# A change to a kernel

A Trainium2 kernel in raw Bass. Each change is traced through the code before it is run; then its result is given, and at the end why.

## The inputs

The reference program's inputs, by name, type and shape:

~~~text
x: float32 [16, 512, 128]
adj: int32 [16, 512, 512]
L0_gnn_W: float32 [128, 128]
L0_gnn_a: float32 [1, 256]
L1_gnn_W: float32 [128, 128]
L1_gnn_a: float32 [256, 1]
L2_gnn_W_w: float32 [128, 128]
L2_gnn_W_b: float32 [128]
L2_gnn_ai_w: float32 [1, 128]
L2_gnn_ai_b: float32 [1]
L2_gnn_aj_w: float32 [1, 128]
L2_gnn_aj_b: float32 [1]
L3_gnn_adj: float32 [1]
L3_gnn_weight: float32 [4, 128, 128]
L3_gnn_bias: float32 [128]
~~~

## The kernel

This version passes the check below. Parts that the changes do not touch are left out, as marked.

~~~python
from contextlib import ExitStack
import concourse.bass as bass
from concourse import mybir
F32 = mybir.dt.float32
BF16 = mybir.dt.bfloat16
I32 = mybir.dt.int32
ALU = mybir.AluOpType
ACT = mybir.ActivationFunctionType
AX = mybir.AxisListType
P = 128
G = 16
N = 512
D = 128
C = N // P
REL = 4
EPS = 1e-5
SLOPE = 0.2
FLOOR = 1e-30
TINY = 1e-37
LAYERS = 3
S1, S2 = 129, 130
FIRST, ALL_STEPS = -4, 2 + G * (LAYERS + 1)
LAST_ATTENTION, ATTENTION_END = G * LAYERS - 4, G * LAYERS + 3
R_EIGHTY, EXPONENT, BIAS, Z, RZ, ABOVE, BELOW, HINGE, WEIGHT = range(9)
LOWEST, BIG = -430.0, 3e38
class Item:
    def __init__(self, l, g, r):
        self.l, self.g, self.r, self.b, self.m = l, g, r % 4, r % 2, g % 8
        self.done = g + (G * l + 1)
        self.of_layer = g + 1
def item(n):
    return Item(n // G, n % G, n % G) if n >= 0 else None
def build(nc, x, adj, adj_rows, w_in, w_out, a_in, b2, ab2, w3, b3, out):
    ctx = ExitStack()
    with ctx:
        def sb(name, shape, dt=F32):
            return ctx.enter_context(nc.sbuf_tensor(name, shape, dt))
        def pb(name, shape, dt=F32):
            return ctx.enter_context(nc.psum_tensor(name, shape, dt))
        sems = {}
        def sem(name):
            if name not in sems:
                sems[name] = ctx.enter_context(nc.semaphore(name))
            return sems[name]
        X = sb("X", [P, G, C, D])
        MT = sb("MT", [P, G, C, N], BF16)
# ... lines 47 to 56 left out
        h_scaled = sb("h_scaled", [P, 2, C, 132])
# ... lines 58 to 64 left out
        PT = sb("PT", [P, 2, C, N])
# ... lines 66 to 77 left out
        rstd = sb("rstd", [P, 2, C])
        neg_mean = sb("neg_mean", [P, 2, C])
        offset = sb("offset", [P, 2, C])
        elu_low_arg = sb("elu_low_arg", [P, C, D])
        split = sb("split", [P, 4, 3, C, D], BF16)
        rest = sb("rest", [P, 2, C, D])
        ident = sb("ident", [P, P])
        ones_bf = sb("ones_bf", [P, 1], BF16)
        col_sum = sb("col_sum", [P, 2, C])
        flag_own = sb("flag_own", [P, 2])
        neg_half = sb("neg_half", [P, C])
        eps_tile = sb("eps_tile", [P, C])
        minus_one = sb("minus_one", [P, C])
        minus_half = sb("minus_half", [P, 1])
        wx = sb("wx", [P, 3, 130])
        w_back = sb("w_back", [P, 3, D])
        a_cols = sb("a_cols", [P, 3, 2])
        w_rel = sb("w_rel", [P, REL, D])
        bias2 = sb("bias2", [P, 130])
        bias2_hi = sb("bias2_hi", [P, 130], BF16)
        bias2_mid = sb("bias2_mid", [P, 130], BF16)
        bias2_rest = sb("bias2_rest", [P, 130])
        bias2_parts = sb("bias2_parts", [P, 130], BF16)
        rank_one = sb("rank_one", [P, 2, P], BF16)
        bias2_col = sb("bias2_col", [P, 1])
        bias3 = sb("bias3", [P, D])
        ab2_sb = sb("ab2_sb", [P, 2])
        shift_k = sb("shift_k", [P, 5])
        b2_a = sb("b2_a", [P, 2])
        floor_col = sb("floor_col", [P, 1])
        minus_full = sb("minus_full", [P, G, C])
        big_col = sb("big_col", [P, G, C])
        flag_int = sb("flag_int", [P, 1], I32)
        xT_ps = pb("xT_ps", [P, N])
        h_ps = pb("h_ps", [P, 2, 512])
        rows_ps = pb("rows_ps", [P, N])
        o_ps = [pb(f"o_ps{b}", [P, C, 256]) for b in range(2)]
        h_all_ps = h_ps[:, :, 0:260].rearrange("p k (c w) -> p k c w", c=2)
        smax_ps, h_mean_ps = h_ps[:, 0, 260:260 + P], h_ps[:, 1, 260:260 + D]
        def h_chunk_ps(c, width):
            return h_ps[:, c // 2, (c % 2) * 130:(c % 2) * 130 + width]
        sums_ps = (xT_ps, rows_ps)
        block = ctx.enter_context(nc.Block())
        def halves_of(chunks):
            return chunks.rearrange("p (k c) w -> p k c w", k=2)
        def pipeline(slot, begin, end, items):
            for n in range(begin, end):
                slot(lambda k, n=n: item(n + k) if n + k < items else None, n)
        def last_layers(attention_slot, relation_slot):
            def slot(at, n):
                if n < ATTENTION_END:
                    attention_slot(lambda k: at(k) if at(k) and at(k).l < LAYERS else None, n)
                relation_slot(lambda k: at(k) if at(k) and at(k).l == LAYERS else None, n)
            return slot
        def halves(it):
            return it.of_layer + (G if it.l == 2 else 0)
        def settle(eng):
            eng.wait_ge(sem("ready"), 1)
        def not_binary(eng):
            eng.wait_ge(sem("flag"), 1)
            return eng.value_load(flag_int[0:1, 0:1], min_val=0, max_val=1) > 0
        @block.sync
        def _(sp):
            def load_x(it):
                sp.dma_start(X[:, it.g, :, :], x[it.g, :, :, :]).then_inc(sem(f"x_in{it.g}"), 16)
            for n in range(G):
                if n >= 2:
                    sp.wait_ge(sem(f"mask_in{n - 2}"), 16)
                load_x(item(n))
            sp.dma_start(w_rel[:, :, :], w3.rearrange("r d o -> d r o")).then_inc(sem("w_late"), 16)
            sp.dma_start(bias3[:, :], b3.partition_broadcast(P)).then_inc(sem("w_late"), 16)
            with sp.If(not_binary(sp)):
                sp.wait_ge(sem("out"), 16 * G)
                with sp.Fori(0, G) as g:
                    settle(sp)
                    sp.wait_ge(sem("re_adj_free"), g + 1)
                    sp.dma_start(adj_in[:, :, :], adj[g, :, :, :]).then_inc(sem("re_in"), 16)
                    sp.dma_start(X[:, g, :, :], x[g, :, :, :]).then_inc(sem("re_in"), 16)
                    sp.wait_ge(sem("re_x"), g * (LAYERS + 1) + (LAYERS + 1))
                    sp.dma_start(out[g, :, :, :], X[:, g, :, :]).then_inc(sem("re_out"), 16)
                sp.wait_ge(sem("re_out"), 16 * G)
        W_IN, B_IN = 16 * 3, 16 * 3
        @block.gpsimd
        def _(pool):
            pool.memset(ident[:], 0.0).then_inc(sem("ident_zero"), 1)
            pool.wait_ge(sem("ident_zero"), 1)
            pool.affine_select(out=ident[:], in_=ident[:], compare_op=ALU.not_equal, fill=1.0, base=0,
                               pattern=[[-1, P]], channel_multiplier=1).then_inc(sem("ident"), 1)
            pool.memset(neg_half[:], -0.5)
            pool.memset(eps_tile[:], EPS)
            pool.memset(minus_one[:], -1.0).then_inc(sem("pool_const"), 1)
            pool.wait_ge(sem("pool_const"), 1)
            def load_mask(it):
                pool.dma_start(MT[:, it.g, :, :], adj[it.g, :, :, :]).then_inc(sem(f"mask_in{it.g}"), 16)
            def mean(it):
                if it.l == 2:
                    if it.g >= 2:
                        pool.wait_ge(sem("y_lin"), it.of_layer - 2)
                elif it.g >= 2:
                    pool.wait_ge(sem("residual"), it.done - 2)
                pool.wait_ge(sem("h_mean"), halves(it))
                if it.l == 0:
                    pool.wait_ge(sem("empty_row"), it.of_layer)
                pool.tensor_tensor(mean_term[:, it.b, :, :],
                                   h_mean[:, it.m, :].unsqueeze(1).broadcast_to([P, C, D]),
                                   empty_row[:, it.g, :].unsqueeze(2).broadcast_to([P, C, D]),
                                   ALU.mult).then_inc(sem("mean_raw"), 1)
            def add_residual(it):
                if it.g >= 2:
                    pool.wait_ge(sem("y_sum"), it.done - 2)
                pool.wait_ge(sem(f"x_in{it.g}"), 16)
                pool.wait_ge(sem("mean_raw"), it.done)
                pool.tensor_tensor(residual[:, it.b, :, :], X[:, it.g, :, :], mean_term[:, it.b, :, :],
                                   ALU.add).then_inc(sem("residual"), 1)
            def scale_h(it):
                if it.l == 1:
                    pool.wait_ge(sem("rz_col"), it.of_layer)
                    by, first = col_tmp[:, it.b, RZ, :], 1
                else:
                    pool.wait_ge(sem("factors"), halves(it))
                    by, first = factors[:, it.b, 2, :], 0
                if it.l > 0 or it.g >= 2:
                    pool.wait_ge(sem("att"), it.done - 2)
                pool.tensor_tensor(h_scaled[:, it.b, :, first:1 + D], hx[:, it.r, :, first:1 + D],
                                   by.unsqueeze(2).broadcast_to([P, C, 1 + D - first]),
                                   ALU.mult).then_inc(sem("h_scaled"), 1)
            def find_rstd(it):
                pool.wait_ge(sem("mean_var"), it.done)
                pool.tensor_tensor(var_eps[:, it.b, :], mean_var[:, it.b, :, 1], eps_tile[:], ALU.add)\
                    .then_inc(sem("var_eps"), 1)
                pool.wait_ge(sem("var_eps"), it.done)
                pool.tensor_tensor(rstd[:, it.b, :], var_eps[:, it.b, :], neg_half[:], ALU.pow)\
                    .then_inc(sem("rstd"), 1)
            def find_offset(it):
                pool.tensor_tensor(neg_mean[:, it.b, :], mean_var[:, it.b, :, 0], minus_one[:], ALU.mult)\
                    .then_inc(sem("neg_mean"), 1)
                pool.wait_ge(sem("rstd"), it.done)
                pool.wait_ge(sem("neg_mean"), it.done)
                pool.tensor_tensor(offset[:, it.b, :], neg_mean[:, it.b, :], rstd[:, it.b, :], ALU.mult)\
                    .then_inc(sem("offset"), 1)
            def elu_low(it):
                pool.wait_ge(sem("elu_exp"), it.done - G)
                pool.tensor_tensor(elu_exp[:, :, :], elu_exp[:, :, :], X[:, it.g, :, :], ALU.add)\
                    .then_inc(sem("elu_low"), 1)
            def attention_slot(at, n):
                if at(8) and at(8).l == 0:
                    load_mask(at(8))
                if at(1) and at(1).l != 1:
                    scale_h(at(1))
                if at(-1) and at(-1).l == 1:
                    elu_low(at(-1))
                if at(-1) and at(-1).l == 0:
                    mean(at(-1))
                    add_residual(at(-1))
                if at(1) and at(1).l == 2:
                    mean(at(1))
                if at(-1) and at(-1).l == 2:
                    elu_low(at(-1))
                if at(-2):
                    find_rstd(at(-2))
                    find_offset(at(-2))
                if at(1) and at(1).l == 1:
                    scale_h(at(1))
            def relation_slot(at, n):
                if at(1):
                    it = at(1)
                    pool.wait_ge(sem("y_sum"), it.done - 2)
                    pool.wait_ge(sem("x_new"), it.done - G)
                    pool.tensor_tensor(residual[:, it.b, :, :], X[:, it.g, :, :],
                                       bias3[:, :].unsqueeze(1).broadcast_to([P, C, D]),
                                       ALU.add).then_inc(sem("residual"), 1)
                if at(-1):
                    find_rstd(at(-1))
                    find_offset(at(-1))
# ... lines 252 to 304 left out
            for g in range(8 + FIRST):
                load_mask(item(g))
            pipeline(attention_slot, FIRST, LAST_ATTENTION, G * LAYERS)
            pool.wait_ge(sem("w_late"), 32)
            pipeline(last_layers(attention_slot, relation_slot), LAST_ATTENTION, ALL_STEPS, G * (LAYERS + 1))
            with pool.If(not_binary(pool)):
                redo()
        @block.tensor
        def _(pe):
            pe.wait_ge(sem("w_in"), W_IN)
            for l in range(LAYERS):
                last = pe.matmul(xT_ps[:, 2 * l:2 * l + 2], w_back[:, l, :], a_cols[:, l, :], start=True, stop=True)
            last.then_inc(sem("wa_ps"), 1)
            pe.wait_ge(sem("ident"), 1)
            pe.wait_ge(sem("wa"), 1)
            pe.wait_ge(sem("ones"), 1)
            def transpose_x(rows):
                for c in range(C):
                    last = pe.transpose(xT_ps[:, c * P:(c + 1) * P], rows[:, c, :], ident[:])
                return last
            def next_transpose(it):
                if it.l > 0 or it.g >= 1:
                    pe.wait_ge(sem("xT"), it.done - 1)
                if it.l == 0:
                    pe.wait_ge(sem(f"x_in{it.g}"), 16)
                else:
                    pe.wait_ge(sem("x_new"), it.done - G)
                transpose_x(X[:, it.g, :, :]).then_inc(sem("xT_ps"), 1)
            def project_layer(l, b):
                for c in range(C):
                    last = pe.matmul(h_chunk_ps(c, 130), xT[:, b, c * P:(c + 1) * P], wx[:, l, :],
                                     start=True, stop=(l != 2))
                    if l == 2:
                        last = pe.matmul(h_chunk_ps(c, 130), rank_one[0:65, 0, :], bias2_parts[0:65, :],
                                         start=False, stop=True)
                if l in (0, 2):
                    last = pe.matmul(h_mean_ps, x_sum[:, b:b + 1].broadcast_to([P, P]), wx[:, l, 0:D],
                                     start=True, stop=(l != 2))
                    if l == 2:
                        last = pe.matmul(h_mean_ps, rank_one[0:65, 1, :], bias2_parts[0:65, 0:D],
                                         start=False, stop=True)
                return last
            def project(it):
                pe.wait_ge(sem("xT"), it.done)
                if it.l > 0 or it.g >= 1:
                    pe.wait_ge(sem("hx"), it.done - 1)
                    pe.wait_ge(sem("smax"), it.done - 1)
                if it.l == 2 and it.g == 0:
                    pe.wait_ge(sem("bias2_parts"), 1)
                last = project_layer(it.l, it.b)
                last.then_inc(sem("h_ps"), 1)
            def spread_max(it):
                pe.wait_ge(sem("smax_own"), it.done)
                pe.transpose(smax_ps, smax_own[:, it.b:it.b + 1].broadcast_to([P, P]), ident[:])\
                    .then_inc(sem("smax_ps"), 1)
            def spread_rows(it):
                if it.l == 1:
                    pe.wait_ge(sem("below"), it.of_layer)
                else:
                    pe.wait_ge(sem("factors"), halves(it))
                last = item(it.done - 2)
                if last and last.l == 1:
                    pe.wait_ge(sem("edge_lin"), last.of_layer * C)
                elif last:
                    pe.wait_ge(sem("PT"), last.done * C)
                for c in range(C):
                    col = col_tmp[:, it.b, BELOW, c:c + 1] if it.l == 1 else factors[:, it.b, 0, c:c + 1]
                    last = pe.transpose(rows_ps[:, c * P:(c + 1) * P], col.broadcast_to([P, P]), ident[:])
                last.then_inc(sem("rows_ps"), 1)
            def attend(it):
                pe.wait_ge(sem("PT"), it.done * C)
                pe.wait_ge(sem("h_scaled"), it.done)
                if it.done > 2 and item(it.done - 3).l == 0:
                    pe.wait_ge(sem("y_sum"), it.done - 2)
                first = 1 if it.l == 1 else 0
                for ic in range(C):
                    for jc in range(C):
                        last = pe.matmul(o_ps[it.b][:, ic, first:1 + D], PT[:, it.b, jc, ic * P:(ic + 1) * P],
                                         h_scaled[:, it.b, jc, first:1 + D], start=(jc == 0), stop=(jc == C - 1))
                last.then_inc(sem("att"), 1)
            def attention_slot(at, n):
                if at(1):
                    spread_rows(at(1))
                if at(2):
                    spread_max(at(2))
                if n == G + 2:
                    pe.wait_ge(sem("flag_own"), 1)
                    pe.wait_ge(sem("xT"), at(3).done)
                    pe.transpose(xT_ps[:, 0:P], flag_own[:, 0:1].broadcast_to([P, P]), ident[:])\
                        .then_inc(sem("flag_ps"), 1)
                    pe.wait_ge(sem("flag_max"), 1)
                if at(4):
                    next_transpose(at(4))
                if at(3):
                    project(at(3))
                if n == -1:
                    pe.wait_ge(sem("b_in"), B_IN)
                    pe.matmul(o_ps[1][:, 0, 0:2], bias2_col[:, 0:1].broadcast_to([P, P]), a_cols[:, 2, :],
                              start=True, stop=True).then_inc(sem("b2_ps"), 1)
                if at(0):
                    attend(at(0))
            def gather(it):
                pe.wait_ge(sem("split"), it.of_layer)
                if it.g == 0:
                    pe.wait_ge(sem("xT"), G * LAYERS)
                elif it.g == 1:
                    pe.wait_ge(sem("PT"), G * LAYERS * C)
                else:
                    pe.wait_ge(sem("sum_taken"), it.of_layer - 2)
                for jc in range(C):
                    for part in range(3):
                        last = pe.matmul(sums_ps[it.b][:], split[:, it.r, part, jc, :], MT[:, it.g, jc, :],
                                         start=(jc == 0 and part == 0), stop=(jc == C - 1 and part == 2))
                last.then_inc(sem("sums"), 1)
            def project_sum(it):
                pe.wait_ge(sem("sum_taken"), it.of_layer)
                if it.g < 2:
                    pe.wait_ge(sem("y_lin"), G - 1 + it.g)
                else:
                    pe.wait_ge(sem("y_sum"), it.done - 2)
                for c in range(C):
                    last = pe.matmul(o_ps[it.b][:, c, 1:1 + D], xT[:, it.b, c * P:(c + 1) * P], w_rel[:, 0, :],
                                     start=True, stop=True)
                last.then_inc(sem("att"), 1)
            def relation_slot(at, n):
                if at(1):
                    gather(at(1))
                if at(0):
                    project_sum(at(0))
            def redo():
                with pe.Fori(0, G) as g:
                    for l in range(LAYERS):
                        k = g * LAYERS + (l + 1)
                        pe.wait_ge(sem("re_x_cur"), g * (LAYERS + 1) + (l + 1))
                        transpose_x(x_cur).then_inc(sem("re_xT_ps"), 1)
                        pe.wait_ge(sem("re_xT"), g * (LAYERS + 1) + (l + 1))
                        last = project_layer(l, 0)
                        last.then_inc(sem("re_h_ps"), 1)
                        pe.wait_ge(sem("re_own"), k)
# ... lines 444 to 483 left out
        def _(act):
# ... lines 485 to 494 left out
            act.wait_ge(sem("ones"), 1)
            def take_xT(it):
                act.wait_ge(sem("xT_ps"), it.done)
                if it.l > 0 or it.g >= 2:
                    act.wait_ge(sem("h_ps"), it.done - 2)
                extra = dict(accum_out=x_sum[:, it.b:it.b + 1]) if it.l in (0, 2) else {}
                act.activation(xT[:, it.b, :], xT_ps[:], ACT.Copy, **extra).then_inc(sem("xT"), 1)
            def take_h(it):
                act.wait_ge(sem("h_ps"), it.done)
                if it.l in (0, 2):
                    if it.l > 0 or it.g >= 8:
                        act.wait_ge(sem("mean_raw"), halves(it) - 8)
                    act.activation(h_mean[:, it.m, :], h_mean_ps, ACT.Copy,
                                   scale=1.0 / N).then_inc(sem("h_mean"), 1)
                act.copy(halves_of(hx[:, it.r, :, 1:131]), h_all_ps).then_inc(sem("hx"), 1)
            def node_factors(it):
                act.wait_ge(sem("smax"), it.done)
                act.activation(shifts[:, it.b, :], shift_k[:, 0:3], ACT.Copy, scale=smax[:, it.b:it.b + 1])\
                    .then_inc(sem("shifts"), 1)
                act.wait_ge(sem("shifts"), halves(it))
                if it.l > 0 or it.g >= 2:
                    act.wait_ge(sem("PT"), (it.done - 2) * C)
                    act.wait_ge(sem("h_scaled"), it.done - 2)
                raw = factors_raw[:, it.b, :, :]
                act.activation(raw[:, 0, :], hx[:, it.r, :, S1], ACT.Relu, scale=1 - SLOPE,
                               bias=shifts[:, it.b, 0:1])
                act.activation(raw[:, 1, :], hx[:, it.r, :, S2], ACT.Exp, scale=1 - SLOPE,
                               bias=shifts[:, it.b, 1:2])
                act.activation(raw[:, 2, :], hx[:, it.r, :, S2], ACT.Exp, scale=SLOPE,
                               bias=shifts[:, it.b, 2:3]).then_inc(sem("factors_raw"), 1)
                act.wait_ge(sem("factors_raw"), halves(it))
                act.activation(factors[:, it.b, 0, :], raw[:, 0, :], ACT.Exp, scale=-1.0)
                act.activation(factors[:, it.b, 1:3, :], raw[:, 1:3, :], ACT.Identity, bias=floor_col[:, 0:1])\
                    .then_inc(sem("factors"), 1)
            def column_hinge(it):
                act.wait_ge(sem("above"), it.of_layer)
                act.activation(col_tmp[:, it.b, HINGE, :], col_tmp[:, it.b, ABOVE, :], ACT.Exp, scale=SLOPE - 1)\
                    .then_inc(sem("hinge"), 1)
            def take_rows(it):
                act.wait_ge(sem("rows_ps"), it.done)
                if it.g >= 1:
                    act.wait_ge(sem("edge_lin"), (it.of_layer - 1) * C)
                act.activation(q_rows[:, :], rows_ps[:], ACT.Exp, scale=SLOPE)
                act.activation(rows_ps[:], rows_ps[:], ACT.Exp).then_inc(sem("rows_taken"), 1)
            def elu(it):
                if it.l > 1 or it.g >= 1:
                    act.wait_ge(sem("elu_exp"), it.done - (G + 1))
                if it.l == 1:
                    act.wait_ge(sem("att"), it.done)
                    lin_ps = o_ps[it.b][:, :, 1:1 + D]
                    act.activation(elu_low_arg[:, :, :], lin_ps, ACT.Relu, scale=-1.0)\
                        .then_inc(sem("elu_low_arg"), 1)
                else:
                    act.wait_ge(sem("y_lin"), it.of_layer)
                    act.activation(elu_low_arg[:, :, :], lin[:, it.b, :, :], ACT.Relu, scale=-1.0)\
                        .then_inc(sem("elu_low_arg"), 1)
                if it.done > G + 1:
                    act.wait_ge(sem("y_sum"), it.done - 1)
                act.wait_ge(sem("elu_low_arg"), it.done - G)
                act.activation(elu_exp[:, :, :], elu_low_arg[:, :, :], ACT.Exp, scale=-1.0)\
                    .then_inc(sem("elu_exp"), 1)
            def normalize(b, g, offset_sem, done, name):
                act.wait_ge(offset_sem, done)
                for c in range(C):
                    last = act.activation(X[:, g, c, :], y[:, b, c, :], ACT.Identity, bias=offset[:, b, c:c + 1],
                                          scale=rstd[:, b, c:c + 1])
                last.then_inc(sem(name), 1)
            def take_norm(it):
                normalize(it.b, it.g, sem("offset"), it.done, "x_new")
            def flag(it):
                act.wait_ge(sem(f"mask_in{it.g}"), 16)
                if it.g >= 1:
                    act.wait_ge(sem("flag_sum"), it.of_layer - 1)
                act.activation(square_out[:, :], MT[:, it.g, :, :].rearrange("p c i -> p (c i)"), ACT.Square,
                               bias=minus_half[:, 0:1], accum_out=flag_sum[:, it.g, :])\
                    .then_inc(sem("flag_sum"), 1)
            def attention_slot(at, n):
                if at(1) and at(1).l == 1:
                    take_rows(at(1))
                if at(-1) and at(-1).l == 1:
                    elu(at(-1))
                if at(2) and at(2).l in (0, 2):
                    node_factors(at(2))
                if at(2) and at(2).l == 1:
                    column_hinge(at(2))
                if at(-1) and at(-1).l == 2:
                    elu(at(-1))
                if at(-3) and at(-3).l != 1:
                    take_norm(at(-3))
                if at(-2) and at(-2).l == 1:
                    take_norm(at(-2))
                if at(3):
                    take_h(at(3))
                if at(4):
                    take_xT(at(4))
                if n == -1:
                    act.wait_ge(sem("b2_ps"), 1)
                    act.copy(b2_a[:, :], o_ps[1][:, 0, 0:2]).then_inc(sem("b2_a"), 1)
                if at(0) and at(0).l == 0:
                    flag(at(0))
            def relation_slot(at, n):
                if at(3):
                    it = at(3)
                    act.wait_ge(sem("split_rest"), it.of_layer)
                    act.copy(split[:, it.r, 1, :, :], rest[:, it.b, :, :]).then_inc(sem("split_mid"), 1)
                if at(4):
                    it = at(4)
                    act.wait_ge(sem("x_new"), it.done - G)
                    if it.g >= 4:
                        act.wait_ge(sem("sums"), it.of_layer - 4)
                    act.copy(split[:, it.r, 0, :, :], X[:, it.g, :, :]).then_inc(sem("split_hi"), 1)
                if at(1):
                    it = at(1)
                    act.wait_ge(sem("sums"), it.of_layer)
                    if it.g >= 2:
                        act.wait_ge(sem("att"), it.done - 2)
                    act.copy(xT[:, it.b, :], sums_ps[it.b][:]).then_inc(sem("sum_taken"), 1)
                if at(-2):
                    it = at(-2)
                    take_norm(it)
                    act.wait_ge(sem("x_new"), it.done)
                    act.dma_start(out[it.g, :, :, :], X[:, it.g, :, :]).then_inc(sem("out"), 16)
            def redo():
                with act.Fori(0, G) as g:
                    for l in range(LAYERS):
                        k = g * LAYERS + (l + 1)
                        act.wait_ge(sem("re_xT_ps"), g * (LAYERS + 1) + (l + 1))
                        act.activation(xT[:, 0, :], xT_ps[:], ACT.Copy, accum_out=x_sum[:, 0:1])\
                            .then_inc(sem("re_xT"), 1)
                        act.wait_ge(sem("re_h_ps"), k)
                        if l != 1:
                            act.activation(h_mean[:, 0, :], h_mean_ps, ACT.Copy,
                                           scale=1.0 / N).then_inc(sem("re_h_mean"), 1)
                        act.copy(halves_of(hx[:, 0, :, 1:131]), h_all_ps).then_inc(sem("re_hx"), 1)
                        act.wait_ge(sem("re_smax"), k)
                        k0 = 3 if l == 1 else 0
                        act.activation(shifts[:, 0, 0:3 if l != 1 else 2], shift_k[:, k0:5 if l == 1 else 3], ACT.Copy,
                                       scale=smax[:, 0:1]).then_inc(sem("re_shifts"), 1)
                        act.wait_ge(sem("re_shifts"), k)
                        if l == 1:
                            act.activation(col_tmp[:, 0, EXPONENT, :], hx[:, 0, :, S2], ACT.Relu, scale=1 - SLOPE,
                                           bias=shifts[:, 0, 0:1]).then_inc(sem("re_terms"), 1)
                            act.wait_ge(sem("re_rows"), k)
                            act.activation(q_rows[:, :], rows_ps[:], ACT.Copy, scale=SLOPE)\
                                .then_inc(sem("re_rows_taken"), 1)
                            for c in range(C):
                                act.wait_ge(sem("re_edge_lin"), g * C + (c + 1))
                                act.activation(edge[:, c, :], edge[:, c, :], ACT.Exp, bias=col_tmp[:, 0, BIAS, c:c + 1],
                                               scale=col_full[:, 0, c:c + 1]).then_inc(sem("re_edge"), 1)
                        else:
                            raw = factors_raw[:, 0, :, :]
                            act.activation(raw[:, 0, :], hx[:, 0, :, S1], ACT.Relu, scale=1 - SLOPE,
                                           bias=shifts[:, 0, 0:1])
                            act.activation(raw[:, 1, :], hx[:, 0, :, S2], ACT.Exp, scale=1 - SLOPE,
                                           bias=shifts[:, 0, 1:2])
                            act.activation(raw[:, 2, :], hx[:, 0, :, S2], ACT.Exp, scale=SLOPE,
                                           bias=shifts[:, 0, 2:3]).then_inc(sem("re_raw"), 1)
                            act.wait_ge(sem("re_raw"), g * 2 + (1 if l == 0 else 2))
                            act.activation(factors[:, 0, 0, :], raw[:, 0, :], ACT.Exp, scale=-1.0)
                            act.activation(factors[:, 0, 1:3, :], raw[:, 1:3, :], ACT.Identity, bias=floor_col[:, 0:1])\
                                .then_inc(sem("re_terms"), 1)
# ... lines 656 to 677 left out
            def redo_norm(g, k):
                settle(act)
                act.wait_ge(sem("re_offset"), k)
                for c in range(C):
                    last = act.activation(X[:, g, c, :], y[:, 0, c, :], ACT.Identity, bias=offset[:, 0, c:c + 1],
                                          scale=rstd[:, 0, c:c + 1])
                last.then_inc(sem("re_x"), 1)
# ... lines 685 to 690 left out
        def _(dve):
# ... lines 692 to 700 left out
            def split_bias2():
                dve.wait_ge(sem("b2_a"), 1)
                dve.tensor_tensor(bias2[:, D:D + 2], b2_a[:, :], ab2_sb[:, :], ALU.add).then_inc(sem("bias2"), 1)
                dve.wait_ge(sem("bias2"), 1)
                dve.tensor_copy(bias2_hi[:, :], bias2[:, :]).then_inc(sem("bias2"), 1)
                dve.wait_ge(sem("bias2"), 2)
                dve.tensor_copy(bias2_parts[0:1, :], bias2_hi[0:1, :])
                dve.tensor_tensor(bias2_rest[:, :], bias2[:, :], bias2_hi[:, :], ALU.subtract)\
                    .then_inc(sem("bias2"), 1)
                dve.wait_ge(sem("bias2"), 3)
                dve.tensor_copy(bias2_mid[:, :], bias2_rest[:, :]).then_inc(sem("bias2"), 1)
                dve.wait_ge(sem("bias2"), 4)
                dve.tensor_copy(bias2_parts[32:33, :], bias2_mid[32:33, :])
                dve.tensor_tensor(bias2_parts[64:65, :], bias2_rest[64:65, :], bias2_mid[64:65, :], ALU.subtract)\
                    .then_inc(sem("bias2_parts"), 1)
            def own_max(it):
                dve.wait_ge(sem("hx"), it.done)
                s = S1 if it.l == 1 else S2
                dve.tensor_reduce(smax_own[:, it.b:it.b + 1], hx[:, it.r, :, s], AX.X, ALU.max)\
                    .then_inc(sem("smax_own"), 1)
            def take_max(it):
                dve.wait_ge(sem("smax_ps"), it.done)
                dve.tensor_reduce(smax[:, it.b:it.b + 1], smax_ps, AX.X, ALU.max).then_inc(sem("smax"), 1)
            def node_terms(it):
                dve.wait_ge(sem("smax"), it.done)
                if it.g >= 2:
                    dve.wait_ge(sem("rows_ps"), it.done - 2)
                dve.tensor_scalar(col_tmp[:, it.b, BELOW, :], hx[:, it.r, :, S1], smax[:, it.b:it.b + 1], LOWEST,
                                  ALU.subtract, ALU.max).then_inc(sem("below"), 1)
                dve.tensor_scalar(col_tmp[:, it.b, ABOVE, :], hx[:, it.r, :, S2], smax[:, it.b:it.b + 1], 0.0,
                                  ALU.add, ALU.max).then_inc(sem("above"), 1)
            def column_weight(it):
                dve.wait_ge(sem("hinge"), it.of_layer)
                dve.wait_ge(sem("big_col"), it.of_layer)
                dve.tensor_tensor(col_tmp[:, it.b, WEIGHT, :], col_tmp[:, it.b, HINGE, :], big_col[:, it.g, :],
                                  ALU.max).then_inc(sem("col_weight"), 1)
            def edges(it):
                dve.wait_ge(sem("rows_taken"), it.of_layer)
                dve.wait_ge(sem("col_weight"), it.of_layer)
                for c in range(C):
                    dve.scalar_tensor_tensor(out=edge[:, c, :], in0=q_rows[:, :],
                                             scalar=col_tmp[:, it.b, WEIGHT, c:c + 1], in1=rows_ps[:],
                                             op0=ALU.mult, op1=ALU.max).then_inc(sem("edge_lin"), 1)
            def weights(it, cs):
                if cs[0] == 0:
                    if it.l > 0 or it.g >= 2:
                        dve.wait_ge(sem("att"), it.done - 2)
                    if it.l != 1:
                        dve.wait_ge(sem("rows_ps"), it.done)
                    if it.l == 0:
                        dve.wait_ge(sem(f"mask_in{it.g}"), 16)
                for c in cs:
                    m = MT[:, it.g, c, :]
                    if it.l == 1:
                        dve.wait_ge(sem("edge_lin"), it.g * C + (c + 1))
                        dve.scalar_tensor_tensor(out=PT[:, it.b, c, :], in0=m, scalar=empty_col[:, it.g, c:c + 1],
                                                 in1=edge[:, c, :], op0=ALU.max, op1=ALU.min,
                                                 accum_out=col_tmp[:, it.b, Z, c:c + 1]).then_inc(sem("PT"), 1)
                    else:
                        extra = dict(accum_out=col_sum[:, it.b, c:c + 1]) if it.l == 0 else {}
                        dve.scalar_tensor_tensor(out=PT[:, it.b, c, :], in0=rows_ps[:],
                                                 scalar=factors[:, it.b, 1, c:c + 1], in1=m, op0=ALU.max,
                                                 op1=ALU.mult, **extra).then_inc(sem("PT"), 1)
            def find_empty_columns(it):
                dve.wait_ge(sem("PT"), it.done * C)
                dve.tensor_scalar(empty_col[:, it.g, :], col_sum[:, it.b, :], 0.0, None, ALU.is_equal)\
                    .then_inc(sem("empty_col"), 1)
                dve.tensor_scalar(big_col[:, it.g, :], col_sum[:, it.b, :], 0.0, BIG, ALU.is_equal, ALU.mult)\
                    .then_inc(sem("big_col"), 1)
            def column_sums(it):
                dve.wait_ge(sem("PT"), it.done * C)
                z = col_tmp[:, it.b, Z, :]
                dve.tensor_scalar(z, z, TINY, None, ALU.max).then_inc(sem("z_col"), 1)
            def column_factors(it):
                dve.wait_ge(sem("z_col"), it.of_layer)
                dve.reciprocal(col_tmp[:, it.b, RZ, :], col_tmp[:, it.b, Z, :]).then_inc(sem("rz_col"), 1)
            def row_sums(it):
                dve.wait_ge(sem("att"), it.done)
                if it.l == 0:
                    dve.tensor_scalar(empty_row[:, it.g, :], o_ps[it.b][:, :, 0], 0.0, None, ALU.is_equal)\
                        .then_inc(sem("empty_row"), 1)
                dve.tensor_scalar(z_row[:, it.b, :], o_ps[it.b][:, :, 0], TINY, None, ALU.max)\
                    .then_inc(sem("z_row"), 1)
            def row_factors(it):
                dve.wait_ge(sem("z_row"), halves(it))
                dve.reciprocal(rz_row[:, it.b, :], z_row[:, it.b, :]).then_inc(sem("rz_row"), 1)
            def take_out(it):
                o = o_ps[it.b]
                if it.l not in (0, 2):
                    dve.wait_ge(sem("att"), it.done)
                if it.l == 2:
                    dve.wait_ge(sem("y_sum"), it.done - 2)
                elif it.l > 0 or it.g >= 2:
                    dve.wait_ge(sem("x_new"), it.done - 2)
                if it.l in (0, 2):
                    dve.wait_ge(sem("rz_row"), halves(it))
                    if it.l == 0:
                        dve.wait_ge(sem("residual"), it.done)
                    else:
                        dve.wait_ge(sem("mean_raw"), halves(it))
                    add, to = (residual, y) if it.l == 0 else (mean_term, lin)
                    for c in range(C):
                        last = dve.scalar_tensor_tensor(out=to[:, it.b, c, :], in0=o[:, c, 1:1 + D],
                                                        scalar=rz_row[:, it.b, c:c + 1], in1=add[:, it.b, c, :],
                                                        op0=ALU.mult, op1=ALU.add)
                    last.then_inc(sem("y_sum" if it.l == 0 else "y_lin"), 1)
                else:
                    dve.wait_ge(sem("residual"), it.of_layer + G)
                    dve.tensor_tensor(y[:, it.b, :, :], o[:, :, 1:1 + D], residual[:, it.b, :, :],
                                      ALU.add).then_inc(sem("y_sum"), 1)
            def add_elu(it):
                dve.wait_ge(sem("elu_low"), it.done - G)
                dve.wait_ge(sem("x_new"), it.done - 2)
                high = o_ps[it.b][:, :, 1:1 + D] if it.l == 1 else lin[:, it.b, :, :]
                dve.scalar_tensor_tensor(out=y[:, it.b, :, :], in0=high, scalar=0.0,
                                         in1=elu_exp[:, :, :], op0=ALU.max, op1=ALU.add).then_inc(sem("y_sum"), 1)
            def moments(b, y_sem, stats_sem, done):
                dve.wait_ge(y_sem, done)
                for c in range(C):
                    last = dve.bn_stats(stats[:, c, :], y[:, b, c, :])
                last.then_inc(stats_sem, 1)
            def mean_and_variance(b, stats_sem, done, name):
                settle(dve)
                dve.wait_ge(stats_sem, done)
                for c in range(C):
                    last = dve.bn_aggr(mean_var[:, b, c, :], stats[:, c, :])
                last.then_inc(sem(name), 1)
            def finish(it):
                if it.l > 0 or it.g >= 1:
                    dve.wait_ge(sem("mean_var"), it.done - 1)
                moments(it.b, sem("y_sum"), sem("stats"), it.done)
            def aggregate(it):
                mean_and_variance(it.b, sem("stats"), it.done, "mean_var")
            def attention_slot(at, n):
                if n == 0:
                    split_bias2()
                if at(-1) and at(-1).l in (0, 2):
                    row_sums(at(-1))
                if at(2):
                    take_max(at(2))
                if at(-1) and at(-1).l in (0, 2):
                    row_factors(at(-1))
                if at(1) and at(1).l == 1:
                    edges(at(1))
                if at(2) and at(2).l == 1:
                    node_terms(at(2))
                if at(-2) and at(-2).l == 0:
                    take_out(at(-2))
                if at(-1) and at(-1).l == 2:
                    take_out(at(-1))
                if at(-2) and at(-2).l == 2:
                    add_elu(at(-2))
                if at(-2) and at(-2).l != 1:
                    finish(at(-2))
                if at(1):
                    weights(at(1), (0, 1))
                if at(-2) and at(-2).l != 1:
                    aggregate(at(-2))
                if at(-1) and at(-1).l == 1:
                    add_elu(at(-1))
                if at(-1) and at(-1).l == 1:
                    finish(at(-1))
                if at(1):
                    weights(at(1), (2, 3))
                if at(3):
                    own_max(at(3))
                if at(1) and at(1).l == 1:
                    column_sums(at(1))
                if at(-1) and at(-1).l == 1:
                    aggregate(at(-1))
                if at(1) and at(1).l == 0:
                    find_empty_columns(at(1))
                if at(2) and at(2).l == 1:
                    column_weight(at(2))
                if at(1) and at(1).l == 1:
                    column_factors(at(1))
                if n == G + 1:
                    dve.wait_ge(sem("flag_sum"), G)
                    dve.tensor_reduce(flag_own[:, 0:1], flag_sum[:, :, 0], AX.X, ALU.max).then_inc(sem("flag_own"), 1)
                    dve.wait_ge(sem("flag_ps"), 1)
                    dve.tensor_reduce(flag_own[:, 1:2], xT_ps[:, 0:P], AX.X, ALU.max).then_inc(sem("flag_max"), 1)
                    dve.wait_ge(sem("flag_max"), 1)
                    dve.tensor_scalar(flag_int[:, :], flag_own[:, 1:2], 0.25 * C * N, None, ALU.is_gt)\
                        .then_inc(sem("flag"), 1)
            def relation_slot(at, n):
                if at(-1):
                    take_out(at(-1))
                    finish(at(-1))
                if at(3):
                    it = at(3)
                    dve.wait_ge(sem("split_mid"), it.of_layer)
                    dve.tensor_tensor(split[:, it.r, 2, :, :], rest[:, it.b, :, :], split[:, it.r, 1, :, :],
                                      ALU.subtract).then_inc(sem("split"), 1)
                if at(4):
                    it = at(4)
                    dve.wait_ge(sem("split_hi"), it.of_layer)
                    if it.g >= 2:
                        dve.wait_ge(sem("split"), it.of_layer - 2)
                    dve.tensor_tensor(rest[:, it.b, :, :], X[:, it.g, :, :], split[:, it.r, 0, :, :], ALU.subtract)\
                        .then_inc(sem("split_rest"), 1)
                if at(-1):
                    aggregate(at(-1))
            def redo():
                dve.sem_inc(sem("re_adj_free"), 1)
                with dve.Fori(0, G) as g:
                    dve.wait_ge(sem("re_in"), g * 32 + 32)
                    for l in range(LAYERS):
                        k = g * LAYERS + (l + 1)
                        k_outer = g * 2 + (1 if l == 0 else 2)
                        if l == 0:
                            dve.tensor_scalar(MT[:, g, :, :], adj_in[:, :, :], 0, None, ALU.not_equal)\
                                .then_inc(sem("re_mask"), 1)
                            dve.wait_ge(sem("re_mask"), g * 2 + 1)
                        if l == 1:
                            positive = square_out[:, :].rearrange("p (c i) -> p c i", c=C)
                            dve.tensor_scalar(positive, adj_in[:, :, :], 0, None, ALU.is_gt)\
                                .then_inc(sem("re_mask"), 1)
                            dve.wait_ge(sem("re_mask"), g * 2 + 2)
                            dve.tensor_scalar(MT[:, g, :, :], positive, 1.0, None, ALU.mult).then_inc(sem("re_positive"), 1)
                            dve.tensor_reduce(col_sum[:, 0, :], positive, AX.X, ALU.add)\
                                .then_inc(sem("re_col_sum"), 1)
                            dve.wait_ge(sem("re_positive"), g + 1)
                            dve.wait_ge(sem("re_col_sum"), g + 1)
                            dve.tensor_scalar(empty_col[:, 0, :], col_sum[:, 0, :], 0.0, None, ALU.is_equal)\
                                .then_inc(sem("re_empty_col"), 1)
                            dve.wait_ge(sem("re_empty_col"), g + 1)
                            dve.tensor_scalar(minus_full[:, 0, :], empty_col[:, 0, :], -1.0, None, ALU.add)
                            dve.tensor_scalar(col_full[:, 0, :], empty_col[:, 0, :], -1.0, 1.0, ALU.mult, ALU.add)\
                                .then_inc(sem("re_col_full"), 1)
                            dve.wait_ge(sem("re_col_full"), g + 1)
                        dve.wait_ge(sem("re_hx"), k)
                        if l == 1:
                            dve.tensor_scalar(col_tmp[:, 0, R_EIGHTY, :], hx[:, 0, :, S2], 1 - SLOPE, None,
                                              ALU.mult).then_inc(sem("re_r_eighty"), 1)
                        dve.tensor_reduce(smax_own[:, 0:1], hx[:, 0, :, S1 if l == 1 else S2], AX.X, ALU.max)\
                            .then_inc(sem("re_own"), 1)
                        dve.wait_ge(sem("re_max_ps"), k)
                        dve.tensor_reduce(smax[:, 0:1], smax_ps, AX.X, ALU.max).then_inc(sem("re_smax"), 1)
                        if l == 1:
                            redo_columns(g, k)
                        else:
                            dve.wait_ge(sem("re_rows"), k)
                            for c in range(C):
# ... lines 944 to 1013 left out
            def redo_moments(k):
                moments(0, sem("re_y"), sem("re_stats"), k)
                mean_and_variance(0, sem("re_stats"), k, "re_mean_var")
# ... lines 1017 to 1020 left out
def kernel(x, adj, L0_gnn_W, L0_gnn_a, L1_gnn_W, L1_gnn_a, L2_gnn_W_w, L2_gnn_W_b, L2_gnn_ai_w, L2_gnn_ai_b,
# ... lines 1022 to 1041 left out
    args = [nc.dram_tensor(name, a.shape, mybir.dt.from_np(a.dtype), kind="ExternalInput").ap()
            for name, a in arrays.items()]
    out = nc.dram_tensor("out", (G, P, C, D), F32, kind="ExternalOutput").ap()
# ... lines 1045 to 1048 left out
~~~

## The check

Each version is built for the chip and then run in the instruction-level simulator with its race detector on. The run must end, and the outputs must be finite and agree with the reference within bounds. A version can fail by a data race, a semaphore race, a deadlock, NaN or inf, wrong values, a read of memory that it has not written, or a refusal by the build. The simulator fills memory that was never written with NaN and refuses most reads of bytes that still belong to an earlier tile.

## Change 1, to the kernel above

~~~diff
--- before.py
+++ after.py
@@ -141,8 +141,8 @@
             def load_x(it):
                 sp.dma_start(X[:, it.g, :, :], x[it.g, :, :, :]).then_inc(sem(f"x_in{it.g}"), 16)
             for n in range(G):
-                if n >= 2:
-                    sp.wait_ge(sem(f"mask_in{n - 2}"), 16)
+                if n >= 4:
+                    sp.wait_ge(sem(f"mask_in{n - 3}"), 16)
                 load_x(item(n))
             sp.dma_start(w_rel[:, :, :], w3.rearrange("r d o -> d r o")).then_inc(sem("w_late"), 16)
             sp.dma_start(bias3[:, :], b3.partition_broadcast(P)).then_inc(sem("w_late"), 16)
@@ -568,6 +568,11 @@
                 act.activation(square_out[:, :], MT[:, it.g, :, :].rearrange("p c i -> p (c i)"), ACT.Square,
                                bias=minus_half[:, 0:1], accum_out=flag_sum[:, it.g, :])\
                     .then_inc(sem("flag_sum"), 1)
+            def take_next(at):
+                if at(3):
+                    take_h(at(3))
+                if at(4):
+                    take_xT(at(4))
             def attention_slot(at, n):
                 if at(1) and at(1).l == 1:
                     take_rows(at(1))
@@ -575,18 +580,19 @@
                     elu(at(-1))
                 if at(2) and at(2).l in (0, 2):
                     node_factors(at(2))
-                if at(2) and at(2).l == 1:
-                    column_hinge(at(2))
                 if at(-1) and at(-1).l == 2:
                     elu(at(-1))
+                in_column_layer = at(1) and at(1).l == 1
+                if in_column_layer:
+                    take_next(at)
                 if at(-3) and at(-3).l != 1:
                     take_norm(at(-3))
                 if at(-2) and at(-2).l == 1:
                     take_norm(at(-2))
-                if at(3):
-                    take_h(at(3))
-                if at(4):
-                    take_xT(at(4))
+                if not in_column_layer:
+                    take_next(at)
+                if at(2) and at(2).l == 1:
+                    column_hinge(at(2))
                 if n == -1:
                     act.wait_ge(sem("b2_ps"), 1)
                     act.copy(b2_a[:, :], o_ps[1][:, 0, 0:2]).then_inc(sem("b2_a"), 1)
@@ -832,11 +838,11 @@
             def aggregate(it):
                 mean_and_variance(it.b, sem("stats"), it.done, "mean_var")
             def attention_slot(at, n):
-                if n == 0:
+                if n == 8:
                     split_bias2()
                 if at(-1) and at(-1).l in (0, 2):
                     row_sums(at(-1))
-                if at(2):
+                if at(2) and not (at(2).l == 1 and at(0).l == 1):
                     take_max(at(2))
                 if at(-1) and at(-1).l in (0, 2):
                     row_factors(at(-1))
@@ -844,6 +850,8 @@
                     edges(at(1))
                 if at(2) and at(2).l == 1:
                     node_terms(at(2))
+                if at(3) and at(1) and at(1).l == 1:
+                    own_max(at(3))
                 if at(-2) and at(-2).l == 0:
                     take_out(at(-2))
                 if at(-1) and at(-1).l == 2:
@@ -856,24 +864,24 @@
                     weights(at(1), (0, 1))
                 if at(-2) and at(-2).l != 1:
                     aggregate(at(-2))
-                if at(-1) and at(-1).l == 1:
-                    add_elu(at(-1))
-                if at(-1) and at(-1).l == 1:
-                    finish(at(-1))
                 if at(1):
                     weights(at(1), (2, 3))
-                if at(3):
+                if at(3) and not (at(1) and at(1).l == 1):
                     own_max(at(3))
                 if at(1) and at(1).l == 1:
                     column_sums(at(1))
-                if at(-1) and at(-1).l == 1:
-                    aggregate(at(-1))
                 if at(1) and at(1).l == 0:
                     find_empty_columns(at(1))
                 if at(2) and at(2).l == 1:
                     column_weight(at(2))
                 if at(1) and at(1).l == 1:
                     column_factors(at(1))
+                if at(3) and at(3).l == 1 and at(1).l == 1:
+                    take_max(at(3))
+                if at(-1) and at(-1).l == 1:
+                    add_elu(at(-1))
+                    finish(at(-1))
+                    aggregate(at(-1))
                 if n == G + 1:
                     dve.wait_ge(sem("flag_sum"), G)
                     dve.tensor_reduce(flag_own[:, 0:1], flag_sum[:, :, 0], AX.X, ALU.max).then_inc(sem("flag_own"), 1)
~~~

### Trace

1. The diff, in order.
- SP: the `load_x` throttle becomes `n >= 4` on `mask_in{n - 3}`; touches `X` and the `x_in` semaphores.
- ACT: `take_next` (`take_h`, `take_xT`) runs before `take_norm` when `at(1).l == 1`; `column_hinge` moves after both. Touches `hx`, `h_mean`, `xT`, `x_sum`, `h_ps`, `xT_ps`, `col_tmp`.
- DVE: `split_bias2` moves from slot 0 to slot 8.
- DVE: in the column layer, `take_max` runs one slot early, at the slot end, on `at(3)`; `own_max(at(3))` moves up behind `node_terms`. Touches `smax`, `smax_ps`, `smax_own`.
- DVE: `add_elu`, `finish`, `aggregate` of `at(-1)` with l == 1 move from before `weights(at(1), (2, 3))` to after `column_factors` and the early `take_max`. Touches `y`, `stats`, `mean_var` and a read of `o_ps[it.b]`.

2. SP. Load n=4 waits `mask_in1` and n=15 waits `mask_in12`. Pool issues masks 0 to 3 before the pipeline and mask n+8 in slot n, so mask 12 goes out in slot 4. Pool first needs `x_in` in `add_residual(at(-1))`, slot 1, for item 0. Loads 0 to 3 wait on nothing. Each target has its own X slice and semaphore. No cycle here.

3. Is `smax` still incremented once per item, in order? Slot 15: at(2)=17, at(0)=15 (l=0), so item 17 is taken early; at the end at(3)=18 and at(1)=16 both have l=1, so 18 is taken. Slot 16 skips 18 because at(0)=16 has l=1, and takes 19. Slot 28 takes 31 at its end. Slot 29 has at(3)=32, l=2, so it takes none at the end and skips 31; slot 30 takes 32 early. Each item is taken exactly once.

4. Does the early `take_max` deadlock? DVE slot 17 waits `smax_ps` for item 20. PE produces it in slot 18, after `spread_rows(19)`. That waits `below` for 19 and `edge_lin` for 18, both earlier in DVE slot 17. `spread_max(20)` waits `smax_own`, from `own_max(20)`, also earlier in slot 17. `own_max(20)` waits `hx` of 20, from ACT slot 17, which needs `project(20)` in PE slot 17, which needs `smax` of 19 from DVE slot 16. PE's flag block at n=18 comes after `spread_max(20)`, so DVE can go on to `flag_own`. The chain moves backwards in slots and does not close.

5. ACT order. Does the later `column_hinge` block `column_weight`? In slot 17 it follows `take_h(20)`, `take_xT(21)` and `take_norm(14)`. These need `smax` 19 (DVE slot 16), x_new of an old item, and `offset` of 14 (Pool slot 16). DVE's `column_weight(19)` can therefore be served. A middle slot, 20: `take_norm(18)` needs `mean_var` of 18, produced at the end of DVE slot 19. That also holds.

6. `take_h` now runs ahead of `take_norm`: is the old `hx` slot free? Slot 15 writes `hx[2]`, last held by item 14, which Pool reads in `scale_h(14)`. `take_h(18)` waits `h_ps` of 18; PE issued `project(18)` after `attend(14)`, which waits `h_scaled` of 14. `pe.wait_ge(sem("h_scaled"), it.done)` closes it. `xT` is guarded by its own `h_ps` wait.

7. `split_bias2` at slot 8: `bias2_parts` is first read by `project(32)` in PE slot 29, behind `wait_ge(sem("bias2_parts"), 1)`. The removed early wait on `b2_a` also ordered ACT's copy from `o_ps[1]` before `attend(1)`. Does anything else? PE slot 1 runs `project(4)` before `attend(1)`; it waits `xT` of 4, made in ACT slot 0, after the copy of slot -1 on ACT's strict FIFO queue. That supplies an order.

8. The `add_elu` move. It reads PSUM directly for l == 1: `high = o_ps[it.b][:, :, 1:1 + D] if it.l == 1`. The same banks are rewritten two items later by `attend`. Take item 16 (b=0): DVE reads `o_ps[0]` in slot 17. `attend(18)` in PE slot 18 writes `o_ps[0]`, with both of its banks shared with that read.
The waits in `attend(18)`, done = 19:
- `PT` ≥ 76: incremented by `weights(18, (2, 3))`. In the old order `add_elu(16)` stood ahead of those, so this count implied the read was over. Now the weights come first, and the count says nothing of it.
- `h_scaled` ≥ 19: Pool's `scale_h(18)`, which waits `rz_col` of 18 and `att` ≥ 17. `rz_col` comes from `column_factors(18)`, also now before `add_elu(16)`.
- `wait_ge(sem("y_sum"), it.done - 2)` applies only if `item(it.done - 3).l == 0`. That is item(16), l=1, so it is skipped.

9. Do earlier waits on the PE queue supply the order indirectly? In slot 18: `spread_rows(19)` waits `below` and `edge_lin`; `spread_max(20)` waits `smax_own`; the flag block waits `flag_max`, which DVE increments at the end of slot 17, after `add_elu(16)`. So m=18 happens to be ordered by that one-time block. Step 8's example needs replacing by a slot without the flag.

10. Slot 19, item 19, with `add_elu(17)` in DVE slot 18 and `o_ps[1]`. PE slot 19 waits: `below` 20, `edge_lin` 19, `smax_own` of 21, all earlier in DVE slot 18; `xT` of 22 and `hx` of 21 from ACT slot 18; `x_new` of item 7; `smax` of 21, from the early `take_max`, which precedes `add_elu(17)`; then `PT` and `h_scaled` of 19. ACT slot 18 reaches those after `elu(17)`, whose `y_sum` wait covers item 16 only. Pool slot 18 reaches `scale_h(19)` after `elu_low(17)` and `find_rstd(16)`; neither waits `y_sum` of 17. No path contains the completion of `add_elu(17)`.
So PE may write `o_ps[1]` while DVE reads it. `take_max(21)` releases PE's `project(22)` and then `attend(19)`, while DVE starts `add_elu(17)`. The Trainium skill's PSUM page says that a TensorE write and a VectorE read in one bank and quadrant are not arbitrated and raise a collision. Items 20 to 33 repeat it, including l=2 items 32 and 33, whose `attend` also skips the `y_sum` wait.

11. `finish` and `aggregate`: slot 17 runs `finish(15)`, `aggregate(15)`, then `add_elu(16)`, `finish(16)`, `aggregate(16)`. The `mean_var` and `y_sum` counts stay in order.

12. Weighing. Takes, counts and slot order show no cycle, and `bias2` and `hx` are closed. The unguarded reuse of `o_ps` by `attend(19)` against `add_elu(17)` is missing an order on every schedule, so a happens-before detector should report it. Overwritten values would be only its consequence. The expected failure is a data race on `o_ps`.

Verdict before the run: it fails with a data race (chance of passing: 5 in 100).

### Result

The version failed with a data race.

~~~text
PsumBankConflict: PSUM bank conflict (core 0): PE WRITE(o_ps1) and the earlier DVE READ(o_ps1) both use PSUM bank 6, partitions 0-31, and nothing orders them: the earlier instruction is DVE instruction #467 and engine PE is only synchronized with DVE instructions through #466.
Prior Instruction I-6438 : DVE TensorScalarPtr wait:S[x_new]>=16 out=[dt.float32@y_set+512:[[1024, 128], [1, 512]]] in=[dt.float32@o_ps1_set+1:[[1024, 128], [256, 4], [1, 128]], 0, dt.float32@elu_exp_set:[[512, 128], [1, 512]]] op0=AluOpType.max reverse0=False op1=AluOpType.add reverse1=False apply_transpose=False is_tensor_scalar_addr=False is_scalar_tensor_tensor=True is_tensor_tensor_scan=False negate_second_output=False  update:S[y_sum]++1
Current Instruction I-2072 :  PE Matmult wait:S[h_scaled]>=20 out=[dt.float32@o_ps1_set+1:[[1024, 128], [1, 128]]] in=[dt.float32@h_scaled_set+529:[[1056, 128], [1, 128]], dt.float32@PT_set+2048:[[4096, 128], [1, 128]]] start_tensor_calc=True stop_tensor_calc=False tile_size=(128, 128) tile_position=(0, 0) 
~~~

## Trying a fix

Step 10 found it: `x_new` >= 16 marks `add_elu(17)`, `h_scaled` >= 20 marks `attend(19)`, and bank 6 belongs to `o_ps1`, whose late read #467 PE never awaits. Where item n-2 has l == 1, `attend` must wait for its `y_sum`; this covers items 18 to 33.

~~~diff
--- before.py
+++ after.py
@@ -375,5 +375,5 @@
                 pe.wait_ge(sem("PT"), it.done * C)
                 pe.wait_ge(sem("h_scaled"), it.done)
-                if it.done > 2 and item(it.done - 3).l == 0:
+                if it.done > 2 and item(it.done - 3).l < 2:
                     pe.wait_ge(sem("y_sum"), it.done - 2)
                 first = 1 if it.l == 1 else 0
~~~

`attend(19)` now waits for `y_sum` >= 18, the count of `add_elu(17)`; ACT's `elu` read precedes that count too. The new risk is a cycle: DVE slot 18 first needs `smax_ps` of 21, but `spread_max(21)` stands before `attend(19)` in PE slot 19. Items 32 and 33 need only DVE slots 31 and 32. A second, hidden race remains possible in left-out lines, but the printed order speaks for a pass. Chance of passing: 90 in 100.

The patched version passed the check.

The pass confirms that the `y_sum` wait orders the pair and closes no cycle in the simulator; the patched version was not run on a chip. The patch cures the fault and keeps the rest of change 1. "must wait for its `y_sum`; this covers items 18 to 33" is too wide: items 18 and 30 to 33 were already ordered through `flag_max` and `smax`.

## Why change 1 failed

A count orders a read only if its increment follows that read. Before the change `add_elu` stood ahead of `weights(at(1), (2, 3))`, so PE's `PT` wait implied that the read was over. The Trainium skill's PSUM page requires order between engines per bank and quadrant; where the two accesses overlap, a chip raises `PSUM_COLLISION` and the reader mostly gets wrong data.

The trace in hindsight. Steps 9 and 10 decided it: step 9 rightly explains why item 18 was spared, and step 10 names the exact pair.

Step 10 is false in "Items 20 to 33 repeat it, including l=2 items 32 and 33". The repeats are items 20 to 29. For item 30, `project(33)` in PE slot 30 waits `smax` of 32, taken at the start of DVE slot 30, after `add_elu(28)` in slot 29. Items 31, 32 and 33 are ordered likewise by `take_max` of 33, 34 and 35.

Step 1 is false for `aggregate`: in the old order `aggregate(at(-1))` with l == 1 already stood behind `weights(at(1), (2, 3))`, after `column_sums`; only `add_elu` and `finish` stood before it. The verdict does not rest on this.

The patched version, which differs from the failing one only in the wait's condition, settles the deadlock and early `take_max` doubts of steps 3 to 5 for the simulator.

To carry over. When a read moves later on its engine's queue, list the semaphore counts that the next writer of those bytes (in PSUM, also the next access by another engine to that bank and quadrant, a read included) waits for, there or earlier on its queue. Check that at least one of them, directly or through other engines, still implies that the read is over. An item that skips a conditional wait has only what the waits taken earlier on its queue proved, up to the counts they waited for.
